# A change to a kernel

A Trainium2 kernel in Tile for eight cores. Each change is traced through the code before it is run; then its result is given, and at the end why.

## The inputs

From the reference program:

~~~python
kernel_name = 'mk_recurrent_d2_jaxref_r8_580015'
~~~

The reference program's inputs, by name, type and shape, before any split over the cores:

~~~text
L0_attn_x: bfloat16 [8, 512, 128]
L0_attn_Wq: bfloat16 [128, 1024]
L0_attn_Wk: bfloat16 [128, 1024]
L0_attn_Wv: bfloat16 [128, 1024]
L0_attn_pre_proj: bfloat16 [16, 16]
L0_attn_post_proj: bfloat16 [16, 16]
L0_attn_mem_k: bfloat16 [16, 16, 64]
L0_attn_mem_v: bfloat16 [16, 16, 64]
L0_attn_Wo: bfloat16 [1024, 128]
L0_attn_bo: bfloat16 [128]
L0_ffn_W1: bfloat16 [8, 128, 256]
L0_ffn_b1: bfloat16 [8, 256]
L0_ffn_W3: bfloat16 [8, 128, 256]
L0_ffn_b3: bfloat16 [8, 256]
L0_ffn_W2: bfloat16 [8, 256, 128]
L0_ffn_b2: bfloat16 [8, 128]
L0_ffn_Wg: bfloat16 [128, 8]
L0_ffn_bg: bfloat16 [8]
L0_ffn_Wf: bfloat16 [128, 128]
L0_ffn_bf: bfloat16 [128]
L1_attn_norm_w: bfloat16 [128]
L1_attn_norm_b: bfloat16 [128]
L1_attn_qkv_w: bfloat16 [384, 128]
L1_attn_qkv_b: bfloat16 [384]
L1_attn_proj_w: bfloat16 [128, 128]
L1_attn_proj_b: bfloat16 [128]
L1_ffn_Wr: bfloat16 [128, 8]
L1_ffn_W1: bfloat16 [8, 128, 512]
L1_ffn_b1: bfloat16 [8, 512]
L1_ffn_W2: bfloat16 [8, 512, 128]
L1_ffn_b2: bfloat16 [8, 128]
~~~

## The kernel

This version passes the check below. Parts that the changes do not touch are left out, as marked.

~~~python
import concourse.bass as bass
from concourse import mybir
F32 = mybir.dt.float32
F16 = mybir.dt.float16
BF = mybir.dt.bfloat16
ALU = mybir.AluOpType
ACT = mybir.ActivationFunctionType
AX = mybir.AxisListType
ALL = ("core_a", "core_b", "hbm")
SC = 1024.0
EPS = 1e-5
def input_shard_spec():
# ... lines 13 to 15 left out
def kernel(tc, ins, outs):
    nc = tc.nc
    ins = {k: v[:] for k, v in ins.items()}
    out = outs[0]
    pid = nc.scalar.partition_id()
    V, S, G, T = nc.vector, nc.scalar, nc.gpsimd, nc.tensor
    with tc.sbuf_pool(name="cst", bufs=1) as cst, tc.sbuf_pool(name="wrk", bufs=2) as wrk, tc.psum_pool(
        name="ps", bufs=1
    ) as ps, tc.manual_schedule():
        def big(dt=F32, n=512):
            return ps.tile([128, n], dt, name="big", tag="big", bufs=4)
        def pt(dt=F32, n=512):
            return ps.tile([128, n], dt, name="pt", tag="pt", bufs=3)
        def acc():
            return ps.tile([128, 512], F32, name="acc", tag="acc", bufs=1)
        def C(shape, dt, name, tag=None):
            return cst.tile(shape, dt, name=name, tag=tag or name)
        x_sb = C([128, 4, 128], BF, "x_sb")
        wqk = C([128, 2, 1024], BF, "wqk", "sh_qk")
        wq, wk = wqk[:, 0], wqk[:, 1]
        wv = C([128, 1024], BF, "wv")
        wo = C([128, 8, 128], BF, "wo")
        pre_o = C([16, 2], BF, "pre_o")
        postT_o = C([16, 2], BF, "postT_o")
        pf = C([16, 2, 16], BF, "pf")
        memkv = C([128, 2, 2, 64], BF, "memkv")
        wg = C([128, 8], BF, "wg")
        w13 = C([128, 2, 8, 256], BF, "w13", "sh_ct")
        w1, w3 = w13[:, 0], w13[:, 1]
        w2 = C([128, 16, 128], BF, "w2", "sh_d1")
        rows = C([64, 128], BF, "rows")
        brow = C([1, 128 * 3 + 8 + 384 + 1024], BF, "brow")
        o_bo, o_bf, o_pb, o_bg, o_qkv, o_b2 = 0, 128, 256, 384, 392, 776
        b2l0 = C([8, 128], BF, "b2l0")
        b1l1 = C([8, 512], BF, "b1l1")
        wf = C([128, 128], BF, "wf")
        qkvw = C([128, 3, 128], BF, "qkvw")
        projw = C([128, 128], BF, "projw")
        wr = C([128, 8], BF, "wr")
        w1b = C([128, 8, 512], BF, "w1b", "sh_w1b")
        w2b = C([128, 8, 4, 128], BF, "w2b")
# ... lines 57 to 82 stand in the diff
        ld(out=brow[:, o_bo : o_bo + 128], in_=ins["L0_attn_bo"].unsqueeze(0))
        ld(out=brow[:, o_bf : o_bf + 128], in_=ins["L0_ffn_bf"].unsqueeze(0))
        ld(out=wf[:], in_=ins["L0_ffn_Wf"])
        ld(out=qkvw[:], in_=ins["L1_attn_qkv_w"].rearrange("(r p) c -> p r c", p=128))
        ld(out=projw[:], in_=ins["L1_attn_proj_w"])
        ld(out=brow[:, o_pb : o_pb + 128], in_=ins["L1_attn_proj_b"].unsqueeze(0))
        ld(out=brow[:, o_qkv : o_qkv + 384], in_=ins["L1_attn_qkv_b"].unsqueeze(0))
        ld(out=wr[:], in_=ins["L1_ffn_Wr"])
        ld(out=brow[:, o_b2 : o_b2 + 1024], in_=ins["L1_ffn_b2"].rearrange("e c -> (e c)").unsqueeze(0))
        ld(out=b1l1[:], in_=ins["L1_ffn_b1"])
        ident = C([128, 128], F32, "ident")
        identb = C([128, 128], BF, "identb")
        identh = C([128, 128], F16, "identh")
        identk = C([128, 128], F16, "identk")
        cmask = C([128, 128], F16, "cmask")
        ones = C([128, 128], BF, "ones")
        ones32 = C([1, 128], F32, "ones32")
        ltri = C([128, 128], BF, "ltri")
        iota = C([128, 80], F32, "iota")
# ... lines 102 to 108 stand in the diff
        V.memset(mhalf[:], -0.5)
        G.memset(ident[:], 0.0)
        G.affine_select(
            out=ident[:], in_=ident[:], pattern=[[-1, 128]], compare_op=ALU.not_equal, fill=1.0, base=0, channel_multiplier=1
        )
        V.memset(ones[:], 1.0)
        V.memset(ones32[:], 1.0)
        V.memset(bd[:], 0.0)
# ... lines 117 to 122 stand in the diff
            return lambda: V.bn_aggr(dst, st[:])
        mv = C([128, 4, 2], F32, "mv")
        ag = [norm_stats(x_sb[:, b], mv[:, b]) for b in range(4)]
        for f in ag:
            f()
        rs = C([128, 4], F32, "rs")
        V.tensor_scalar(rs[:], mv[:, :, 1], EPS, None, op0=ALU.add)
        rstd = C([128, 4], F32, "rstd")
        G.tensor_tensor(rstd[:], rs[:], mhalf[:, 0:4], op=ALU.pow)
# ... lines 132 to 280 stand in the diff
        bvc = C([128, 1], F16, "bvc")
        pp2 = C([128, 2, 2, 16], F32, "pp2")
        kronk = C([128, 2, 16, 16], F32, "kronk")
        kronv = C([128, 2, 16, 16], F16, "kronv")
        tk = C([128, 2, 128], F32, "tk")
        zv = C([128, 2, 128], F16, "zv")
        rh = C([128, 16, 16], F16, "rh")
# ... lines 288 to 348 stand in the diff
        def y_one(k):
            p = big()
            r, o = k // 2, (k % 2) * 128
            mh, ml = every[:, r, o : o + 128], every[:, r, 256 + o : 384 + o]
            T.matmul(p[:], mh, xh[:], start=True, stop=False)
            T.matmul(p[:], mh, xl[:], start=False, stop=False)
            T.matmul(p[:], ml, xh[:], start=False, stop=True)
            S.copy(yh[:, k], p[:])
            V.tensor_tensor(yl[:, k], p[:], yh[:, k], op=ALU.subtract)
        def mem_d(b):
            p = pt()
            ib = slice(b * 128, b * 128 + 128)
            rhf, rlf = rh[:].rearrange("p k m -> p (k m)"), rl[:].rearrange("p k m -> p (k m)")
            T.matmul(p[:, 0:256], xh[:, ib], rhf, start=True, stop=False)
            T.matmul(p[:, 0:256], xh[:, ib], rlf, start=False, stop=False)
            T.matmul(p[:, 0:256], xl[:, ib], rhf, start=False, stop=True)
            cat[b] = wrk.tile([128, 16, 32], F32, name="cat", bufs=2)
            S.copy(cat[b][:, :, 8:24], p[:, 0:256].rearrange("p (k m) -> p k m", m=16))
        def u_quarter(jb, q):
            p = pt()
            T.matmul(p[:], xh[:, jb * 128 : jb * 128 + 128], every[:, 2 * q : 2 * q + 2, 512:768], start=True, stop=True)
            S.copy(u[:, jb, 4 * q : 4 * q + 4].rearrange("p h c -> p (h c)"), p[:])
        x1 = C([128, 4, 128], F32, "x1", "xn32")
# ... lines 372 to 377 left out
        CT = C([80, 8, 512], F16, "CT", "sh_ct")
        wr32 = C([128, 8], F32, "wr32")
        qkb32 = C([1, 256], F32, "qkb32")
        g0 = C([128, 4, 128], F32, "g0")
# ... lines 382 to 389 stand in the diff
            pv = p[:].rearrange("p (b c) -> p b c", b=4)
            S.activation(th[:], pv, ACT.Tanh, scale=0.5)
            yield
            V.scalar_tensor_tensor(g0[:], th[:], 1.0, pv, op0=ALU.add, op1=ALU.mult)
            yield
            t = pt(BF, 1024)
            T.transpose(t[:, 0:32], rows[32:64], identb[32:64, 32:64])
            for r in range(2):
                T.transpose(t[:, 128 + 128 * r : 256 + 128 * r], qkvw[:, r], identb[:])
            T.transpose(t[:, 384:512], projw[:], identb[:])
            yield
            S.copy(wqkT[:], t[:, 128:384])
            S.copy(projT[:], t[:, 384:512])
            V.tensor_copy(cols[:, 32:64], t[:, 0:32])
            G.tensor_copy(bvc[:], cols[:, 36:37])
            G.tensor_copy(wr32[:], wr[:])
            G.tensor_copy(qkb32[:], brow[:, o_qkv : o_qkv + 256])
            G.memset(ltri[:], 1.0)
            G.affine_select(
                out=ltri[:], in_=ltri[:], pattern=[[1, 128]], compare_op=ALU.is_gt, fill=0.0, base=0, channel_multiplier=-1
            )
            G.iota(iota[:], pattern=[[1, 80]], base=0, channel_multiplier=0, allow_small_or_imprecise_dtypes=True)
            G.tensor_copy(sel80[:], ident[0:8, 0:8].unsqueeze(2).to_broadcast([8, 8, 80]))
            yield
            for q in range(4):
                u_quarter(1, q)
                yield
        def u_bg(jb):
            for q in range(4):
                u_quarter(jb, q)
                yield
        def layer1_block(b, s_ps):
            bs = slice(b * 128, b * 128 + 128)
# ... lines 423 to 487 left out
            V.tensor_tensor(
                D1[:, b],
                po[:].unsqueeze(2).to_broadcast([128, 8, 80]),
                iota[:].unsqueeze(1).to_broadcast([128, 8, 80]),
                op=ALU.is_equal,
            )
            dp = wrk.tile([128, 8, 80], F16, name="dp")
            for q in range(4):
                yield
                G.tensor_tensor(
                    dp[:, 2 * q : 2 * q + 2],
                    D1[:, b, 2 * q : 2 * q + 2],
                    p1[:, 2 * q : 2 * q + 2].unsqueeze(2).to_broadcast([128, 2, 80]),
                    op=ALU.mult,
                )
            yield
            mt = pt(F16, 1024)
            for e in range(8):
                T.transpose(mt[0:80, e * 128 : e * 128 + 128], dp[:, e], identh[:])
            yield
# ... lines 508 to 520 stand in the diff
        dof = {}
        etile = {}
        plan = {}
        def at(step, phase, f):
            plan.setdefault((step, phase), []).append(f)
        def flush(step, phase):
# ... lines 527 to 588 stand in the diff
                    identh[:].unsqueeze(1).to_broadcast([128, k, 128]),
# ... lines 590 to 642 stand in the diff
            if b not in s_of:
                s_of[b] = acc()
                T.matmul(s_of[b][:, 0:128], ones[0:1, :], brow[:, o_bo : o_bo + 128], start=True, stop=False)
            f(s_of[b][:, 0:128], avcount[b] == avtotal[b] - 1)
            avcount[b] += 1
            if avcount[b] == avtotal[b]:
# ... lines 649 to 684 stand in the diff
        m = pt()
        for b in range(4):
            T.matmul(m[:, 0:128], qk[:, b, 0:128], qk[:, b, 128:256], start=(b == 0), stop=(b == 3))
        rsq = float(1.0 / (512.0**0.5))
        nm = C([128, 1], F32, "nm")
        V.tensor_reduce(nm[:], m[:, 0:128], axis=AX.X, op=ALU.max)
        V.tensor_scalar(nm[:], nm[:], -rsq, None, op0=ALU.mult)
        pe = C([128, 128], F32, "pe")
        psum_ = C([128, 1], F32, "psum_")
        S.activation(pe[:], m[:, 0:128], ACT.Exp, bias=nm[:], scale=rsq, accum_out=psum_[:])
        V.reciprocal(psum_[:], psum_[:])
        ph = C([128, 128], F16, "ph")
        V.tensor_scalar(ph[:], pe[:], psum_[:], None, op0=ALU.mult)
        m = pt()
        T.matmul(m[:, 0:128], ph[:], projT[:], start=True, stop=True)
        wp = C([128, 128], F16, "wp")
        S.copy(wp[:], m[:, 0:128])
# ... lines 702 to 709 left out
        for b in range(4):
            o = s1_ps[:, b * 128 : b * 128 + 128]
            bs = slice(b * 128, b * 128 + 128)
# ... lines 713 to 725 left out
        for k in range(4):
            for half in range(2):
                hp = big()
                T.matmul(hp[:, 0:320], b1l1[:, k * 128 : k * 128 + 128], se[:, 320 * half : 320 * half + 320], start=True, stop=True, skip_group_check=True)
                for e4 in range(4):
                    e = half * 4 + e4
                    T.matmul(
# ... lines 733 to 737 left out
                        skip_group_check=True,
# ... lines 739 to 744 left out
        for half in range(2):
            yp = yps[half]
            T.matmul(yp[0:80, :], ones[0:1, 0:80], brow[:, o_b2 + 512 * half : o_b2 + 512 * half + 512], start=True, stop=True, skip_group_check=True)
            for e4 in range(4):
                e = half * 4 + e4
                for k in range(4):
                    T.matmul(
# ... lines 752 to 756 left out
                        skip_group_check=True,
# ... lines 758 to 773 left out
        with tc.collective(replica_groups=[list(range(8))], shared_outs=[allx[:]], sems=1) as cc:
            (recv3,) = cc.sems
            cc.remote_dma_broadcast_einops(allx[:], x2[:], remote_sem=recv3, repeat="R p f -> S p R f")
            cc.wait_inc(recv3, 16, acquire=[allx[:]])
# ... lines 778 to 780 left out
~~~

## The check

Each version is built for the chip and then run in the instruction-level simulator with its race detector on. The run must end, and the outputs must be finite and agree with the reference within bounds. A version can fail by a data race, a semaphore race, a deadlock, NaN or inf, wrong values, a read of memory that it has not written, or a refusal by the build. The simulator fills memory that was never written with NaN and refuses most reads of bytes that still belong to an earlier tile. Tile gives a tile its slot at its first write; tiles of one tag take their slots in the order in which the code first writes them, while other ready work may be reordered; a deadlock over slots is found when the kernel is built. The race detector takes semaphore waits and drains, with what follows from them, as order. Queue order serves between TensorE's matmuls and transposes, except in the row-tile case below; on another engine it does not order a compute instruction's write after an earlier compute instruction's read, whatever the distance. It also counts as data races, when nothing orders them, two engines on one PSUM bank and 32-partition quadrant, reads included; two matmuls from different row tiles of one tiling mode into one bank and quadrant; and two Pool instructions in which different Q7 cores both read or both write the same 16 partitions, the cores being counted from each operand's start partition. A wait on an engine's compute instruction covers its earlier compute instructions. Most reads of SBUF or PSUM bytes last written under another tensor's name are refused, padding included.

## Change 1, to the kernel above

~~~diff
--- before.py
+++ after.py
@@ -57,26 +57,27 @@
         V.memset(rows[32:64], 0.0)
         ld = nc.sync.dma_start
         ld2 = nc.scalar.dma_start
+        lg_ = nc.gpsimd.dma_start
+        ld2(out=wk, in_=ins["L0_attn_Wk"])
         ld(out=x_sb[:], in_=ins["L0_attn_x"][0].rearrange("(b p) c -> p b c", p=128))
-        ld2(out=wk, in_=ins["L0_attn_Wk"])
         ld(out=wq, in_=ins["L0_attn_Wq"])
         ld2(out=pre_o[:], in_=ins["L0_attn_pre_proj"][:, bass.ds(pid * 2, 2)])
         ld2(out=postT_o[:], in_=ins["L0_attn_post_proj"][bass.ds(pid * 2, 2), :].rearrange("o k -> k o"))
+        ld(out=w1, in_=ins["L0_ffn_W1"].rearrange("e c h -> c e h"))
+        ld(out=rows[0:16], in_=ins["L0_ffn_b1"].rearrange("e (c p) -> (e c) p", p=128))
+        ld(out=rows[16:32], in_=ins["L0_ffn_b3"].rearrange("e (c p) -> (e c) p", p=128))
+        ld(out=w3, in_=ins["L0_ffn_W3"].rearrange("e c h -> c e h"))
+        ld(out=wg[:], in_=ins["L0_ffn_Wg"])
+        ld(out=brow[:, o_bg : o_bg + 8], in_=ins["L0_ffn_bg"].unsqueeze(0))
         ld(out=wv[:], in_=ins["L0_attn_Wv"])
         ld(out=wo[:], in_=ins["L0_attn_Wo"].rearrange("(c p) o -> p c o", p=128))
-        ld(out=wg[:], in_=ins["L0_ffn_Wg"])
-        ld(out=brow[:, o_bg : o_bg + 8], in_=ins["L0_ffn_bg"].unsqueeze(0))
-        ld(out=rows[0:16], in_=ins["L0_ffn_b1"].rearrange("e (c p) -> (e c) p", p=128))
-        ld(out=rows[16:32], in_=ins["L0_ffn_b3"].rearrange("e (c p) -> (e c) p", p=128))
-        ld(out=w1, in_=ins["L0_ffn_W1"].rearrange("e c h -> c e h"))
-        ld(out=w3, in_=ins["L0_ffn_W3"].rearrange("e c h -> c e h"))
+        ld(out=w2[:], in_=ins["L0_ffn_W2"].rearrange("e (k p) o -> p (e k) o", p=128))
         ld(out=b2l0[:], in_=ins["L0_ffn_b2"])
         for x, nm in enumerate(("L0_attn_mem_k", "L0_attn_mem_v")):
             for two in range(2):
                 ld(out=memkv[:, x, two], in_=ins[nm].rearrange("(c two) m d -> two c m d", two=2)[two])
         ld(out=pf[:, 0], in_=ins["L0_attn_pre_proj"])
         ld(out=pf[:, 1], in_=ins["L0_attn_post_proj"])
-        ld(out=w2[:], in_=ins["L0_ffn_W2"].rearrange("e (k p) o -> p (e k) o", p=128))
         ld(out=rows[32:33], in_=ins["L1_attn_norm_w"].unsqueeze(0))
         ld(out=rows[33:34], in_=ins["L1_attn_norm_b"].unsqueeze(0))
         ld(out=rows[34:37], in_=ins["L1_attn_qkv_b"].rearrange("(r p) -> r p", p=128))
@@ -102,7 +103,6 @@
         mhalf = C([128, 8], F32, "mhalf")
         sel64 = C([16, 16, 64], BF, "sel64")
         sel16 = C([16, 16, 16], BF, "sel16")
-        sel128 = C([8, 8, 128], F16, "sel128")
         sel80 = C([8, 8, 80], BF, "sel80")
         mask16 = C([128, 16], F32, "mask16")
         bd = C([128, 2, 8, 2, 16], BF, "bd")
@@ -117,6 +117,8 @@
         V.tensor_copy(identb[:], ident[:])
         V.tensor_copy(sel64[:], ident[0:16, 0:16].unsqueeze(2).to_broadcast([16, 16, 64]))
         S.preload_act_table(ACT.Exp)
+        G.tensor_copy(sel16[:], ident[0:16, 0:16].unsqueeze(2).to_broadcast([16, 16, 16]))
+        G.tensor_copy(identh[:], ident[:])
         def norm_stats(src, dst):
             st = wrk.tile([128, 6], F32, name="bnst", bufs=4)
             V.bn_stats(st[:], src)
@@ -132,149 +134,34 @@
         tk_ = pt(BF, 1024)
         for c in range(8):
             T.transpose(tk_[:, c * 128 : (c + 1) * 128], wk[:, c * 128 : (c + 1) * 128], identb[:])
-        tq_ = big(BF, 1024)
+        tq_ = pt(BF, 1024)
         for c in range(8):
             T.transpose(tq_[:, c * 128 : (c + 1) * 128], wq[:, c * 128 : (c + 1) * 128], identb[:])
         wqT = C([128, 8, 128], F32, "wqT")
         S.copy(wqT[:], tq_[:, 0:1024].rearrange("p (c a) -> p c a", a=128))
-        m = acc()
-        for c in range(8):
-            T.matmul(m[:, c * 2 : c * 2 + 2], sel64[:, 2 * c : 2 * c + 2].rearrange("p a b -> p (a b)"), pre_o[:], start=True, stop=True)
-            T.matmul(m[:, 16 + c * 2 : 18 + c * 2], sel64[:, 2 * c : 2 * c + 2].rearrange("p a b -> p (a b)"), postT_o[:], start=True, stop=True)
-        preP = C([128, 8, 2], F32, "preP")
-        V.tensor_scalar(preP[:], m[:, 0:16].rearrange("p (c o) -> p c o", o=2), SC * 0.125, None, op0=ALU.mult)
-        postP = C([128, 8, 2], F32, "postP")
-        V.tensor_copy(postP[:], m[:, 16:32].rearrange("p (c o) -> p c o", o=2))
-        wks = C([128, 8, 2, 128], F32, "wks", "sh_w1b")
+        V.tensor_reduce(mask16[:], ident[:].rearrange("p (g m) -> p m g", m=16), axis=AX.X, op=ALU.add)
         xn32 = C([128, 4, 128], F32, "xn32")
-        for c0 in range(0, 8, 4):
-            sl = slice(c0, c0 + 4)
-            V.tensor_tensor(
-                wks[:, sl],
-                tk_[:, c0 * 128 : c0 * 128 + 512].rearrange("p (c a) -> p c a", a=128).unsqueeze(2).to_broadcast([128, 4, 2, 128]),
-                preP[:, sl].unsqueeze(3).to_broadcast([128, 4, 2, 128]),
-                op=ALU.mult,
-            )
-            for b in range(c0 // 2, c0 // 2 + 2):
-                V.tensor_scalar(
-                    xn32[:, b], x_sb[:, b], mv[:, b, 0:1], rstd[:, b : b + 1], op0=ALU.subtract, op1=ALU.mult
-                )
+        for b in range(4):
+            V.tensor_scalar(xn32[:, b], x_sb[:, b], mv[:, b, 0:1], rstd[:, b : b + 1], op0=ALU.subtract, op1=ALU.mult)
         xh = C([128, 512], F16, "xh")
         xl = C([128, 512], F16, "xl")
-        mp = big()
-        for c in range(8):
-            T.matmul(mp[:, 0:256], wqT[:, c], wks[:, c].rearrange("p o b -> p (o b)"), start=(c == 0), stop=(c == 7))
-            if c == 3:
-                p = big()
-                for b in range(4):
-                    T.transpose(p[:, b * 128 : (b + 1) * 128], xn32[:, b], ident[:])
-                S.copy(xh[:], p[:, 0:512])
-                V.tensor_tensor(xl[:], p[:, 0:512], xh[:], op=ALU.subtract)
-        wos = C([128, 8, 2, 128], F16, "wos", "sh_ht")
-        for c0 in range(0, 8, 4):
-            sl = slice(c0, c0 + 4)
-            G.tensor_tensor(
-                wos[:, sl],
-                wo[:, sl].unsqueeze(2).to_broadcast([128, 4, 2, 128]),
-                postP[:, sl].unsqueeze(3).to_broadcast([128, 4, 2, 128]),
-                op=ALU.mult,
-            )
-        wvT = C([128, 8, 128], BF, "wvT")
-        tv_ = pt(BF, 1024)
-        for c in range(8):
-            T.transpose(tv_[:, c * 128 : (c + 1) * 128], wv[:, c * 128 : (c + 1) * 128], identb[:])
-        S.copy(wvT[:], tv_[:].rearrange("p (c a) -> p c a", a=128))
-        mine = C([128, 768], F16, "mine")
-        every = C([128, 8, 768], F16, "every", "sh_ev")
-        S.copy(mine[:, 0:256], mp[:, 0:256])
-        V.tensor_tensor(mine[:, 256:512], mp[:, 0:256], mine[:, 0:256], op=ALU.subtract)
-        p = pt()
-        for c in range(8):
-            T.matmul(p[:, 0:256], wvT[:, c], wos[:, c].rearrange("p o b -> p (o b)"), start=(c == 0), stop=(c == 7))
-        V.tensor_copy(mine[:, 512:768], p[:, 0:256])
+        p = big()
+        for b in range(4):
+            T.transpose(p[:, b * 128 : (b + 1) * 128], xn32[:, b], ident[:])
+        S.copy(xh[:], p[:])
+        V.tensor_tensor(xl[:], p[:], xh[:], op=ALU.subtract)
         G.memset(cmask[:], 0.0)
         G.affine_select(
             out=cmask[:], in_=cmask[:], pattern=[[-1, 128]], compare_op=ALU.is_ge, fill=-60000.0, base=0, channel_multiplier=1
         )
-        with tc.collective(replica_groups=[list(range(8))], shared_outs=[every[:]], sems=1) as cc:
-            (recv,) = cc.sems
-            cc.remote_dma_broadcast_einops(every[:], mine[:], remote_sem=recv, repeat="R p f -> S p R f")
-            V.tensor_copy(sel128[:], ident[0:8, 0:8].unsqueeze(2).to_broadcast([8, 8, 128]))
-            V.tensor_copy(identh[:], ident[:])
-            V.tensor_scalar(identk[:], ident[:], 1024.0, None, op0=ALU.mult)
-            V.tensor_copy(sel16[:], ident[0:16, 0:16].unsqueeze(2).to_broadcast([16, 16, 16]))
-            V.tensor_reduce(mask16[:], ident[:].rearrange("p (g m) -> p m g", m=16), axis=AX.X, op=ALU.add)
-            cols = C([128, 64], F32, "cols")
-            m = acc()
-            for b in range(4):
-                o = m[:, b * 8 : b * 8 + 8]
-                bs = slice(b * 128, b * 128 + 128)
-                T.matmul(o, xh[:, bs], wg[:], start=True, stop=False)
-                T.matmul(o, xl[:, bs], wg[:], start=False, stop=False)
-                T.matmul(o, ones[0:1, :], brow[:, o_bg : o_bg + 8], start=False, stop=True)
-            t = pt(BF, 1024)
-            T.transpose(t[:, 0:32], rows[0:32], identb[0:32, 0:32])
-            V.tensor_copy(cols[:, 0:32], t[:, 0:32])
-            lg = C([128, 4, 8], F32, "lg")
-            V.tensor_copy(lg[:], m[:, 0:32].rearrange("p (b e) -> p b e", e=8))
-            w0 = C([128, 4, 8], F32, "w0")
-            gmx = C([128, 4, 8], F32, "gmx")
-            gex = C([128, 4, 8], F32, "gex")
-            gsm = C([128, 4], F32, "gsm")
-            gse = C([128, 4, 8], F32, "gse")
-            for b in range(4):
-                V.max(gmx[:, b], lg[:, b])
-            V.tensor_tensor(gex[:], lg[:], gmx[:, :, 0:1].to_broadcast([128, 4, 8]), op=ALU.subtract)
-            S.activation(gex[:], gex[:], ACT.Exp)
-            V.tensor_tensor(gse[:], lg[:], gmx[:, :, 1:2].to_broadcast([128, 4, 8]), op=ALU.is_ge)
-            V.tensor_reduce(gsm[:], gex[:], axis=AX.X, op=ALU.add)
-            V.tensor_tensor(gse[:], gex[:], gse[:], op=ALU.mult)
-            V.reciprocal(gsm[:], gsm[:])
-            V.tensor_tensor(w0[:], gse[:], gsm[:].unsqueeze(2).to_broadcast([128, 4, 8]), op=ALU.mult)
-            m = acc()
-            for b in range(4):
-                T.transpose(m[0:8, b * 128 : b * 128 + 128], w0[:, b], ident[:])
-            wT = C([8, 512], F16, "wT")
-            V.tensor_copy(wT[:], m[0:8, :])
-            mx_ps = acc()
-            hws = []
-            def ffn_w2(i):
-                T.matmul(mx_ps[:], w2[:, i], hws[i][:], start=False, stop=(i == 15))
-            T.matmul(mx_ps[:], b2l0[:], wT[:], start=True, stop=False)
-            wb = None
-            pend = None
-            for i in range(16):
-                e, k = i // 2, i % 2
-                hp, hp3 = big(), big()
-                T.matmul(hp[:], w1[:, e, k * 128 : k * 128 + 128], xh[:], start=True, stop=True)
-                T.matmul(hp3[:], w3[:, e, k * 128 : k * 128 + 128], xh[:], start=True, stop=True)
-                if k == 0:
-                    wb_ps = pt()
-                    T.matmul(wb_ps[:], sel128[:, e], wT[:], start=True, stop=True)
-                if i >= 3:
-                    ffn_w2(i - 3)
-                t1 = wrk.tile([128, 512], F32, name="t1", bufs=2)
-                S.activation(t1[:], hp[:], ACT.Identity, bias=cols[:, i : i + 1])
-                if pend is not None:
-                    pend()
-                V.scalar_tensor_tensor(t1[:], hp3[:], cols[:, 16 + i : 17 + i], t1[:], op0=ALU.add, op1=ALU.mult)
-                if k == 0:
-                    wb = wrk.tile([128, 512], F16, name="wb", bufs=3)
-                    V.tensor_copy(wb[:], wb_ps[:])
-                def pend(t1=t1, wb=wb):
-                    hs = wrk.tile([128, 512], F16, name="hs", bufs=3)
-                    S.activation(hs[:], t1[:], ACT.Silu)
-                    hw = wrk.tile([128, 512], F16, name="hw", bufs=3)
-                    G.tensor_tensor(hw[:], hs[:], wb[:], op=ALU.mult)
-                    hws.append(hw)
-            pend()
-            for i in range(13, 16):
-                ffn_w2(i)
-            cc.wait_inc(recv, 16, acquire=[every[:]])
-        ld(out=w1b[:], in_=ins["L1_ffn_W1"].rearrange("e c h -> c e h"))
-        for e in range(8):
-            ld(out=w2b[:, e], in_=ins["L1_ffn_W2"][e].rearrange("(k p) o -> p k o", p=128))
-        mxT = C([128, 512], F16, "mxT")
+        cols = C([128, 64], F32, "cols")
+        preP = C([128, 8, 2], F32, "preP")
+        postP = C([128, 8, 2], F32, "postP")
+        wks = C([128, 8, 2, 128], F32, "wks", "sh_w1b")
+        wos = C([128, 8, 2, 128], F16, "wos", "sh_ht")
+        wvT = C([128, 8, 128], BF, "wvT")
+        mine = C([128, 768], F16, "mine")
+        every = C([128, 8, 768], F16, "every", "sh_ev")
         ppF = C([16, 2, 16], BF, "ppF")
         wqkT = C([128, 256], F32, "wqkT")
         projT = C([128, 128], BF, "projT")
@@ -288,61 +175,197 @@
         rl = C([128, 16, 16], F16, "rl")
         vm = C([128, 2, 128], F16, "vm")
         wqTb = C([128, 8, 128], BF, "wqTb")
-        G.tensor_copy(wqTb[:], wqT[:])
+        mixed = C([128, 4, 128], F32, "mixed")
+        mixT = C([128, 512], F16, "mixT")
+        w0 = C([128, 4, 8], F32, "w0")
+        wT = C([8, 512], F16, "wT")
+        def gates():
+            m = pt()
+            for b in range(4):
+                o = m[:, b * 8 : b * 8 + 8]
+                bs = slice(b * 128, b * 128 + 128)
+                T.matmul(o, xh[:, bs], wg[:], start=True, stop=False)
+                T.matmul(o, xl[:, bs], wg[:], start=False, stop=False)
+                T.matmul(o, ones[0:1, :], brow[:, o_bg : o_bg + 8], start=False, stop=True)
+            lg = C([128, 4, 8], F32, "lg")
+            V.tensor_copy(lg[:], m[:, 0:32].rearrange("p (b e) -> p b e", e=8))
+            gmx = C([128, 4, 8], F32, "gmx")
+            gex = C([128, 4, 8], F32, "gex")
+            gsm = C([128, 4], F32, "gsm")
+            gse = C([128, 4, 8], F32, "gse")
+            for b in range(4):
+                V.max(gmx[:, b], lg[:, b])
+            G.tensor_tensor(gex[:], lg[:], gmx[:, :, 0:1].to_broadcast([128, 4, 8]), op=ALU.subtract)
+            S.activation(gex[:], gex[:], ACT.Exp)
+            yield
+            V.tensor_tensor(gse[:], lg[:], gmx[:, :, 1:2].to_broadcast([128, 4, 8]), op=ALU.is_ge)
+            V.tensor_reduce(gsm[:], gex[:], axis=AX.X, op=ALU.add)
+            G.tensor_tensor(gse[:], gex[:], gse[:], op=ALU.mult)
+            yield
+            V.reciprocal(gsm[:], gsm[:])
+            G.tensor_tensor(w0[:], gse[:], gsm[:].unsqueeze(2).to_broadcast([128, 4, 8]), op=ALU.mult)
+            yield
+            m = pt()
+            for b in range(4):
+                T.transpose(m[0:8, b * 128 : b * 128 + 128], w0[:, b], ident[:])
+            V.tensor_copy(wT[:], m[0:8, :])
+            yield
+            m = pt()
+            for b in range(4):
+                T.matmul(m[:, b * 128 : b * 128 + 128], wT[:, b * 128 : b * 128 + 128], b2l0[:], start=True, stop=True)
+            S.copy(mixed[:].rearrange("p b o -> p (b o)"), m[:])
+        def fold():
+            mp = acc()
+            m = big()
+            for c in range(8):
+                sl = sel64[:, 2 * c : 2 * c + 2].rearrange("p a b -> p (a b)")
+                T.matmul(m[:, c * 2 : c * 2 + 2], sl, pre_o[:], start=True, stop=True)
+                T.matmul(m[:, 16 + c * 2 : 18 + c * 2], sl, postT_o[:], start=True, stop=True)
+            V.tensor_scalar(preP[:], m[:, 0:16].rearrange("p (c o) -> p c o", o=2), SC * 0.125, None, op0=ALU.mult)
+            V.tensor_copy(postP[:], m[:, 16:32].rearrange("p (c o) -> p c o", o=2))
+            yield
+            for c0 in (0, 4):
+                sl = slice(c0, c0 + 4)
+                V.tensor_tensor(
+                    wks[:, sl],
+                    tk_[:, c0 * 128 : c0 * 128 + 512].rearrange("p (c a) -> p c a", a=128).unsqueeze(2).to_broadcast([128, 4, 2, 128]),
+                    preP[:, sl].unsqueeze(3).to_broadcast([128, 4, 2, 128]),
+                    op=ALU.mult,
+                )
+                G.tensor_tensor(
+                    wos[:, sl],
+                    wo[:, sl].unsqueeze(2).to_broadcast([128, 4, 2, 128]),
+                    postP[:, sl].unsqueeze(3).to_broadcast([128, 4, 2, 128]),
+                    op=ALU.mult,
+                )
+                yield
+                for c in range(c0, c0 + 4):
+                    T.matmul(mp[:, 0:256], wqT[:, c], wks[:, c].rearrange("p o b -> p (o b)"), start=(c == 0), stop=(c == 7))
+            tv_ = pt(BF, 1024)
+            for c in range(8):
+                T.transpose(tv_[:, c * 128 : (c + 1) * 128], wv[:, c * 128 : (c + 1) * 128], identb[:])
+            yield
+            S.copy(wvT[:], tv_[:].rearrange("p (c a) -> p c a", a=128))
+            S.copy(mine[:, 0:256], mp[:, 0:256])
+            yield
+            V.tensor_tensor(mine[:, 256:512], mp[:, 0:256], mine[:, 0:256], op=ALU.subtract)
+            p = pt()
+            for c in range(8):
+                T.matmul(p[:, 0:256], wvT[:, c], wos[:, c].rearrange("p o b -> p (o b)"), start=(c == 0), stop=(c == 7))
+            yield
+            V.tensor_copy(mine[:, 512:768], p[:, 0:256])
+            cc.remote_dma_broadcast_einops(every[:], mine[:], remote_sem=recv, repeat="R p f -> S p R f")
+        def memory():
+            G.tensor_copy(wqTb[:], wqT[:])
+            t = pt(BF, 1024)
+            T.transpose(t[:, 0:128], memkv[:, 0].rearrange("p t d -> p (t d)"), identb[:])
+            T.transpose(t[:, 128:256], memkv[:, 1].rearrange("p t d -> p (t d)"), identb[:])
+            T.transpose(t[0:16, 768:784], pf[:, 1], identb[0:16, 0:16])
+            yield
+            G.tensor_copy(ppF[:, 0], pf[:, 0])
+            V.tensor_copy(ppF[:, 1], t[0:16, 768:784])
+            for w in range(2):
+                V.tensor_copy(
+                    bd[64 * w : 64 * w + 64, :, :, w],
+                    t[64 * w : 64 * w + 64, 0:256].rearrange("p (x c m) -> p x c m", x=2, m=16),
+                )
+            yield
+            m = pt()
+            for w in range(2):
+                for g in range(2):
+                    T.matmul(
+                        m[:, 32 * w + 16 * g : 32 * w + 16 * g + 16],
+                        sel16[:, 8 * g : 8 * g + 8].rearrange("p a b -> p (a b)"),
+                        ppF[:, w],
+                        start=True,
+                        stop=True,
+                    )
+            p = pt()
+            for c in range(8):
+                o = 32 * (c % 4)
+                oc = (c // 4) * 128
+                T.matmul(p[o : o + 32, oc : oc + 128], bd[:, 0, c].rearrange("p t m -> p (t m)"), wqTb[:, c], start=True, stop=True, tile_position=(0, o))
+                T.matmul(p[o : o + 32, 256 + oc : 384 + oc], bd[:, 1, c].rearrange("p t m -> p (t m)"), wo[:, c], start=True, stop=True, tile_position=(0, o))
+            yield
+            V.tensor_scalar(pp2[:, 0], m[:, 0:32].rearrange("p (g k) -> p g k", g=2), SC * 0.125, None, op0=ALU.mult)
+            V.tensor_copy(pp2[:, 1], m[:, 32:64].rearrange("p (g k) -> p g k", g=2))
+            S.copy(tk[:], p[:, 0:256].rearrange("p (g a) -> p g a", g=2))
+            S.copy(zv[:], p[:, 256:512].rearrange("p (g a) -> p g a", g=2))
+            yield
+            for g in range(2):
+                for w, kr in enumerate((kronk, kronv)):
+                    G.tensor_tensor(
+                        kr[:, g],
+                        pp2[:, w, g].unsqueeze(2).to_broadcast([128, 16, 16]),
+                        mask16[:].unsqueeze(1).to_broadcast([128, 16, 16]),
+                        op=ALU.mult,
+                    )
+                yield
+            yield
+            p = pt()
+            for g in range(2):
+                T.matmul(p[:, 0:256], tk[:, g], kronk[:, g].rearrange("p k m -> p (k m)"), start=(g == 0), stop=(g == 1))
+            for q in range(2):
+                for g in range(2):
+                    T.matmul(p[:, 256 + q * 128 : 384 + q * 128], kronv[:, g, 8 * q : 8 * q + 8].rearrange("p k m -> p (k m)"), zv[:, g], start=(g == 0), stop=(g == 1))
+            yield
+            S.copy(rh[:].rearrange("p k m -> p (k m)"), p[:, 0:256])
+            S.copy(vm[:], p[:, 256:512].rearrange("p (g a) -> p g a", g=2))
+            V.tensor_tensor(rl[:].rearrange("p k m -> p (k m)"), p[:, 0:256], rh[:].rearrange("p k m -> p (k m)"), op=ALU.subtract)
+        bg = []
+        def run_bg(k):
+            for gen in list(bg[:k]):
+                try:
+                    next(gen)
+                except StopIteration:
+                    bg.remove(gen)
         t = pt(BF, 1024)
-        T.transpose(t[:, 0:128], memkv[:, 0].rearrange("p t d -> p (t d)"), identb[:])
-        T.transpose(t[:, 128:256], memkv[:, 1].rearrange("p t d -> p (t d)"), identb[:])
-        T.transpose(t[0:16, 768:784], pf[:, 1], identb[0:16, 0:16])
-        V.tensor_copy(ppF[:, 0], pf[:, 0])
-        V.tensor_copy(ppF[:, 1], t[0:16, 768:784])
-        for w in range(2):
-            V.tensor_copy(
-                bd[64 * w : 64 * w + 64, :, :, w],
-                t[64 * w : 64 * w + 64, 0:256].rearrange("p (x c m) -> p x c m", x=2, m=16),
-            )
-        S.copy(mxT[:], mx_ps[:])
-        m = acc()
-        for w in range(2):
-            for g in range(2):
-                T.matmul(
-                    m[:, 32 * w + 16 * g : 32 * w + 16 * g + 16],
-                    sel16[:, 8 * g : 8 * g + 8].rearrange("p a b -> p (a b)"),
-                    ppF[:, w],
-                    start=True,
-                    stop=True,
-                )
-        V.tensor_copy(pp2[:], m[:, 0:64].rearrange("p (w g k) -> p w g k", w=2, g=2))
-        for g in range(2):
-            V.scalar_tensor_tensor(
-                kronk[:, g],
-                pp2[:, 0, g].unsqueeze(2).to_broadcast([128, 16, 16]),
-                SC * 0.125,
-                mask16[:].unsqueeze(1).to_broadcast([128, 16, 16]),
-                op0=ALU.mult,
-                op1=ALU.mult,
-            )
-            V.tensor_tensor(
-                kronv[:, g],
-                pp2[:, 1, g].unsqueeze(2).to_broadcast([128, 16, 16]),
-                mask16[:].unsqueeze(1).to_broadcast([128, 16, 16]),
-                op=ALU.mult,
-            )
-        p = pt()
-        for c in range(8):
-            o = 32 * (c % 4)
-            T.matmul(p[o : o + 32, (c // 4) * 128 : (c // 4) * 128 + 128], bd[:, 0, c].rearrange("p t m -> p (t m)"), wqTb[:, c], start=True, stop=True, tile_position=(0, o))
-            T.matmul(p[o : o + 32, 256 + (c // 4) * 128 : 384 + (c // 4) * 128], bd[:, 1, c].rearrange("p t m -> p (t m)"), wo[:, c], start=True, stop=True, tile_position=(0, o))
-        S.copy(tk[:], p[:, 0:256].rearrange("p (g a) -> p g a", g=2))
-        S.copy(zv[:], p[:, 256:512].rearrange("p (g a) -> p g a", g=2))
-        p = pt()
-        for g in range(2):
-            T.matmul(p[:, 0:256], tk[:, g], kronk[:, g].rearrange("p k m -> p (k m)"), start=(g == 0), stop=(g == 1))
-        for q in range(2):
-            for g in range(2):
-                T.matmul(p[:, 256 + q * 128 : 384 + q * 128], kronv[:, g, 8 * q : 8 * q + 8].rearrange("p k m -> p (k m)"), zv[:, g], start=(g == 0), stop=(g == 1))
-        S.copy(rh[:].rearrange("p k m -> p (k m)"), p[:, 0:256])
-        S.copy(vm[:], p[:, 256:512].rearrange("p (g a) -> p g a", g=2))
-        V.tensor_tensor(rl[:].rearrange("p k m -> p (k m)"), p[:, 0:256], rh[:].rearrange("p k m -> p (k m)"), op=ALU.subtract)
+        T.transpose(t[:, 0:32], rows[0:32], identb[0:32, 0:32])
+        V.tensor_copy(cols[:, 0:32], t[:, 0:32])
+        with tc.collective(replica_groups=[list(range(8))], shared_outs=[every[:]], sems=1) as cc:
+            (recv,) = cc.sems
+            bg = [gates(), fold()]
+            hs = {}
+            t1s = {}
+            def ffn_silu(i):
+                hs[i] = wrk.tile([128, 512], F16, name="hs", bufs=4)
+                S.activation(hs[i][:], t1s[i][:], ACT.Silu)
+            def ffn_out(e):
+                y = pt()
+                for b in range(4):
+                    bs = slice(b * 128, b * 128 + 128)
+                    for k in range(2):
+                        T.matmul(y[:, bs], hs[2 * e + k][:, bs], w2[:, 2 * e + k], start=(k == 0), stop=(k == 1))
+                for b in range(4):
+                    V.scalar_tensor_tensor(
+                        mixed[:, b], y[:, b * 128 : b * 128 + 128], w0[:, b, e : e + 1], mixed[:, b], op0=ALU.mult, op1=ALU.add
+                    )
+            run_bg(2)
+            for i in range(16):
+                e, k = i // 2, i % 2
+                hp, hp3 = big(), big()
+                T.matmul(hp[:], w1[:, e, k * 128 : k * 128 + 128], xh[:], start=True, stop=True)
+                T.matmul(hp3[:], w3[:, e, k * 128 : k * 128 + 128], xh[:], start=True, stop=True)
+                t1 = t1s[i] = wrk.tile([128, 512], F32, name="t1", bufs=3)
+                S.activation(t1[:], hp[:], ACT.Identity, bias=cols[:, i : i + 1])
+                if i >= 1:
+                    ffn_silu(i - 1)
+                V.scalar_tensor_tensor(t1[:], hp3[:], cols[:, 16 + i : 17 + i], t1[:], op0=ALU.add, op1=ALU.mult)
+                if i >= 5 and i % 2:
+                    ffn_out((i - 5) // 2)
+                if i == 4:
+                    bg.append(memory())
+                run_bg(2)
+            ffn_silu(15)
+            for e in (6, 7):
+                ffn_out(e)
+            while bg:
+                run_bg(2)
+            cc.wait_inc(recv, 16, acquire=[every[:]])
+        V.tensor_scalar(identk[:], ident[:], 1024.0, None, op0=ALU.mult)
+        ld(out=w1b[:], in_=ins["L1_ffn_W1"].rearrange("e c h -> c e h"))
+        for e in range(8):
+            ld(out=w2b[:, e], in_=ins["L1_ffn_W2"][e].rearrange("(k p) o -> p k o", p=128))
         yh = C([128, 16, 512], F16, "yh")
         yl = C([128, 16, 512], F16, "yl")
         u = C([128, 4, 16, 128], F16, "u")
@@ -382,8 +405,13 @@
         def setup_bg():
             p = pt()
             for b in range(4):
+                T.transpose(p[:, b * 128 : b * 128 + 128], mixed[:, b], ident[:])
+            S.copy(mixT[:], p[:])
+            yield
+            p = pt()
+            for b in range(4):
                 o = p[:, b * 128 : b * 128 + 128]
-                T.matmul(o, mxT[:, b * 128 : b * 128 + 128], wf[:], start=True, stop=False)
+                T.matmul(o, mixT[:, b * 128 : b * 128 + 128], wf[:], start=True, stop=False)
                 T.matmul(o, ones[0:1, :], brow[:, o_bf : o_bf + 128], start=False, stop=True)
             yield
             th = C([128, 4, 128], F32, "th0")
@@ -508,13 +536,11 @@
             for q in range(2):
                 S.copy(CT[:, 4 * q : 4 * q + 4, bs], mt[0:80, 512 * q : 512 * q + 512].rearrange("p (e t) -> p e t", e=4))
                 yield
-        units = [(b, h) for b in range(4) for h in range(16)]
-        NU = len(units)
         PER = (4, 2, 1, 1)
-        AHEAD = 3
+        steps = [(b, h) for b in range(4) for h in range(0, 16, PER[b])]
+        NS = len(steps)
         cat = {}
-        bg = [setup_bg(), u_bg(2), u_bg(3)]
-        dtile = {}
+        bg.extend([setup_bg(), u_bg(2), u_bg(3)])
         atile = {}
         s_of = {}
         amt = {}
@@ -527,62 +553,71 @@
             for f in plan.pop((step, phase), []):
                 f()
         def emit_d(n):
-            b, h = units[n]
+            b, h0 = steps[n]
             W = 128 * (b + 1)
             ib = slice(b * 128, b * 128 + 128)
-            if h % PER[b] == 0:
-                dtile[b] = big()
-            dt_ = dtile[b]
-            base = W * (h % PER[b])
-            d = dof[n] = dt_[:, base : base + W]
-            T.matmul(d, yh[:, h, ib], xh[:, 0:W], start=True, stop=False, skip_group_check=True)
-            T.matmul(d, yh[:, h, ib], xl[:, 0:W], start=False, stop=False, skip_group_check=True)
-            T.matmul(d, yl[:, h, ib], xh[:, 0:W], start=False, stop=False, skip_group_check=True)
-            T.matmul(dt_[:, base + b * 128 : base + W], identk[:], cmask[:], start=False, stop=True, skip_group_check=True)
-            V.max(cat[b][:, h, 0:8], d)
+            dt_ = dof[n] = big()
+            for i in range(PER[b]):
+                d = dt_[:, i * W : i * W + W]
+                h = h0 + i
+                T.matmul(d, yh[:, h, ib], xh[:, 0:W], start=True, stop=False, skip_group_check=True)
+                T.matmul(d, yh[:, h, ib], xl[:, 0:W], start=False, stop=False, skip_group_check=True)
+                T.matmul(d, yl[:, h, ib], xh[:, 0:W], start=False, stop=False, skip_group_check=True)
+                T.matmul(dt_[:, i * W + b * 128 : i * W + W], identk[:], cmask[:], start=False, stop=True, skip_group_check=True)
+            for i in range(PER[b]):
+                V.max(cat[b][:, h0 + i, 0:8], dt_[:, i * W : i * W + W])
         def emit_top(n):
-            b, h = units[n]
+            b, h0 = steps[n]
             W = 128 * (b + 1)
+            P = PER[b]
             ct = cat[b]
-            V.max(ct[:, h, 24:32], ct[:, h, 0:24])
-            nb_ = wrk.tile([128, 1], F32, name="nb_", bufs=6)
-            G.tensor_scalar(nb_[:], ct[:, h, 24:25], -1.0 / SC, None, op0=ALU.mult)
+            for h in range(h0, h0 + P):
+                V.max(ct[:, h, 24:32], ct[:, h, 0:24])
+            nb_ = wrk.tile([128, P], F32, name=f"nb{P}", bufs=4)
+            G.tensor_scalar(nb_[:], ct[:, h0 : h0 + P, 24], -1.0 / SC, None, op0=ALU.mult)
             def exp():
                 e16 = etile[n] = wrk.tile([128, 512], F16, name="e16", bufs=3)
-                S.activation(e16[:, 0:W], dof[n], ACT.Exp, bias=nb_[:], scale=1.0 / SC)
+                for i in range(P):
+                    S.activation(e16[:, i * W : i * W + W], dof[n][:, i * W : i * W + W], ACT.Exp, bias=nb_[:, i : i + 1], scale=1.0 / SC)
             at(n + 1, "exp", exp)
             at(n + 2, "mask", lambda: emit_mask(n))
-            if n % 4 == 3:
-                emit_group(n // 4, n)
+            if (h0 + P) % 4 == 0:
+                emit_group(n)
         def emit_mask(n):
-            b, h = units[n]
+            b, h0 = steps[n]
             W = 128 * (b + 1)
-            if n % 4 == 0:
-                atile[n // 4] = wrk.tile([128, 4, 512], F16, name="A", bufs=3)
-            V.scalar_tensor_tensor(
-                atile[n // 4][:, n % 4, 0:W], dof[n], cat[b][:, h, 31:32], etile[n][:, 0:W], op0=ALU.is_ge, op1=ALU.mult
-            )
-        def emit_group(g, n0):
-            b, h = units[4 * g]
+            if h0 % 4 == 0:
+                atile[b, h0 // 4] = wrk.tile([128, 4, 512], F16, name="A", bufs=3)
+            A = atile[b, h0 // 4]
+            for i in range(PER[b]):
+                V.scalar_tensor_tensor(
+                    A[:, h0 % 4 + i, 0:W],
+                    dof[n][:, i * W : i * W + W],
+                    cat[b][:, h0 + i, 31:32],
+                    etile[n][:, i * W : i * W + W],
+                    op0=ALU.is_ge,
+                    op1=ALU.mult,
+                )
+        def emit_group(n0):
+            b = steps[n0][0]
+            per = PER[b]
+            h = steps[n0][1] + per - 4
             ct = cat[b][:, h : h + 4]
             te = wrk.tile([128, 4, 24], F32, name="te", bufs=2)
             den = wrk.tile([128, 4], F32, name="den", bufs=3)
             dg = wrk.tile([128, 4, 128], F16, name="dg", bufs=3)
             mk = wrk.tile([128, 4, 16], F32, name="mk", bufs=2)
             if h % 8 == 0:
-                amt[g // 2] = wrk.tile([128, 8, 16], F16, name="am", bufs=2)
-            am = amt[g // 2]
+                amt[b, h // 8] = wrk.tile([128, 8, 16], F16, name="am", bufs=2)
+            am = amt[b, h // 8]
             hh = h % 8
             G.tensor_tensor(te[:], ct[:, :, 8:32], ct[:, :, 24:25].to_broadcast([128, 4, 24]), op=ALU.subtract)
             at(n0 + 1, "exp", lambda: S.activation(te[:], te[:], ACT.Exp, scale=1.0 / SC))
             at(n0 + 2, "v0", lambda: V.tensor_reduce(den[:], te[:, :, 16:24], axis=AX.X, op=ALU.add))
             at(n0 + 2, "v1", lambda: V.reciprocal(den[:], den[:]))
-            at(
-                n0 + 3,
-                "v0",
-                lambda: V.tensor_tensor(mk[:], ct[:, :, 8:24], ct[:, :, 31:32].to_broadcast([128, 4, 16]), op=ALU.is_ge),
-            )
-            per = PER[b]
+            def late():
+                V.tensor_tensor(mk[:], ct[:, :, 8:24], ct[:, :, 31:32].to_broadcast([128, 4, 16]), op=ALU.is_ge)
+            at(n0 + 2, "v0", late)
             def dgs(i, k):
                 G.tensor_tensor(
                     dg[:, i : i + k],
@@ -590,53 +625,49 @@
                     den[:, i : i + k].unsqueeze(2).to_broadcast([128, k, 128]),
                     op=ALU.mult,
                 )
-            k = min(per, 2)
-            for i in range(0, 4, k):
-                at(n0 + 2 + i // k, "g", lambda i=i: dgs(i, k))
-            at(n0 + 4, "g", lambda: G.tensor_tensor(mk[:], mk[:], te[:, :, 0:16], op=ALU.mult))
-            at(
-                n0 + 5,
-                "g",
-                lambda: G.tensor_tensor(am[:, hh : hh + 4], mk[:], den[:].unsqueeze(2).to_broadcast([128, 4, 16]), op=ALU.mult),
-            )
+            def am1():
+                G.tensor_tensor(mk[:], mk[:], te[:, :, 0:16], op=ALU.mult)
+            def am2():
+                G.tensor_tensor(am[:, hh : hh + 4], mk[:], den[:].unsqueeze(2).to_broadcast([128, 4, 16]), op=ALU.mult)
             for i in range(0, 4, per):
-                step = n0 + (4 if per == 4 else 3 + i // per)
-                at(step, "t", lambda i=i, step=step: emit_t(g, list(range(i, i + per)), dg, step))
+                at(n0 + 3 + i // per, "g", lambda i=i: dgs(i, per))
+                at(n0 + 4 + i // per, "t", lambda i=i: emit_t(b, h, i, dg, n0 + 4 + i // per))
+            at(n0 + 3 + (b >= 2), "g", am1)
+            at(n0 + 3 + 2 * (b >= 2), "g", am2)
             if h % 8 == 4:
-                at(n0 + 6, "t", lambda: emit_mem(g, am, n0 + 6))
-        def emit_mem(g, am, step):
-            b, h = units[4 * g]
+                sm = n0 + 5 + 2 * (b >= 2)
+                at(sm, "t", lambda: emit_mem(b, h, am, sm))
+        def emit_mem(b, h, am, step):
             p = pt(F16, 1024)
             T.transpose(p[:, 0:128], am[:].rearrange("p h m -> p (h m)"), identh[:])
             amT = wrk.tile([128, 128], F16, name="amT")
             S.copy(amT[:], p[:, 0:128])
             def av(sp, last):
                 T.matmul(sp, amT[:], vm[:, h // 8], start=False, stop=last)
-            at(step + 2, "av", lambda: emit_av(b, av))
-        def emit_t(g, heads, dg, step):
-            b, h = units[4 * g]
+            at(step + 1 + (b >= 2), "av", lambda: emit_av(b, av))
+        def emit_t(b, h, i0, dg, step):
             W = 128 * (b + 1)
-            A = atile[g]
+            A = atile[b, h // 4]
             p = pt()
-            for i, h4 in enumerate(heads):
+            P = PER[b]
+            for i in range(P):
                 for jb in range(b + 1):
                     o = i * W + jb * 128
-                    T.matmul(p[:, o : o + 128], A[:, h4, jb * 128 : 128 + jb * 128], dg[:, h4], start=True, stop=True)
+                    T.matmul(p[:, o : o + 128], A[:, i0 + i, jb * 128 : 128 + jb * 128], dg[:, i0 + i], start=True, stop=True)
             aT = wrk.tile([128, 512], F16, name="aT", bufs=4)
-            n_ = W * len(heads)
-            S.copy(aT[:, 0:n_], p[:, 0:n_])
+            S.copy(aT[:, 0 : W * P], p[:, 0 : W * P])
             def av(sp, last):
-                for i, h4 in enumerate(heads):
+                for i in range(P):
                     for jb in range(b + 1):
                         o = i * W + jb * 128
                         T.matmul(
                             sp,
                             aT[:, o : o + 128],
-                            u[:, jb, h + h4],
+                            u[:, jb, h + i0 + i],
                             start=False,
-                            stop=(last and i == len(heads) - 1 and jb == b),
+                            stop=(last and i == P - 1 and jb == b),
                         )
-            at(step + 2, "av", lambda: emit_av(b, av))
+            at(step + 1 + (b >= 2), "av", lambda: emit_av(b, av))
         avcount = {b: 0 for b in range(4)}
         avtotal = {b: 16 // PER[b] + 2 for b in range(4)}
         def emit_av(b, f):
@@ -649,36 +680,33 @@
                 l1 = layer1_block(b, s_of[b][:, 0:128])
                 next(l1)
                 bg.append(l1)
-        def run_bg(k):
-            for gen in list(bg[:k]):
-                try:
-                    next(gen)
-                except StopIteration:
-                    bg.remove(gen)
         mem_d(0)
-        for k in range(AHEAD):
+        for k in range(4):
             y_one(k)
         for q in range(4):
             u_quarter(0, q)
         n = 0
-        while n < NU or plan:
+        while n < NS or plan:
             flush(n, "v0")
-            if n < NU:
-                b, h = units[n]
-                if b == 0 and h + AHEAD < 16:
-                    y_one(h + AHEAD)
-                if h == 12 and b < 3:
+            if n < NS:
+                b, h = steps[n]
+                emit_d(n)
+                if b < 3 and h == 16 - max(4, PER[b]):
                     mem_d(b + 1)
-                emit_d(n)
             flush(n, "t")
             flush(n, "exp")
+            flush(n, "g")
             flush(n, "mask")
-            if n < NU:
+            if n < NS:
                 emit_top(n)
+                if b == 0:
+                    for k in range(h + 4, min(h + 8, 16)):
+                        y_one(k)
             flush(n, "v1")
-            flush(n, "g")
             flush(n, "av")
-            run_bg(1 if n < 24 else 2)
+            b = steps[min(n, NS - 1)][0]
+            for _ in range((3, 2, 1, 1)[b]):
+                run_bg(1 if b < 2 else 2)
             n += 1
         while bg:
             run_bg(len(bg))
~~~

### Trace

1. The diff, hunk by hunk.
- Loads: reordered on `ld`. `lg_` is defined and no printed line uses it.
- `sel128` goes. `sel16` and `identh` are now written early on GpSimd.
- Setup: `tq_` moves from `big` to `pt`. The gate, fold and memory work become the generators `gates`, `fold` and `memory`. The FFN weights W2 output per token into `mixed`. `hs` gets 4 slots and `t1` gets 3; `wb` and `hw` go.
- `identk` is written after the collective.
- `setup_bg` transposes `mixed` into `mixT`.
- Attention: steps of `PER[b]` heads replace units. Phases are renumbered, with tags `nb4`, `nb2`, `nb1`, `te`, `den`, `dg`, `mk`, `am`, `A`, `aT`, `big`, `pt`, `acc`.

2. Space. `wb` and `hw` free 6 KiB per partition; `t1` and `hs` add 3 KiB. `mixed` plus `mixT` equal `mxT` plus `sel128`. The total falls. PSUM stays 4 + 3 + 1 = 8 banks.

3. Are the generators consumed before their results are read?
- `gates` yields four times: the call before the loop, then i=0, 1, 2. It ends at i=3 with `mixed` written.
- `ffn_out(0)` comes at i=5, so `w0` and `mixed` exist.
- `fold` makes `mine[:, 512:768]` and the broadcast at i=5, and `cc.wait_inc(recv, 16, ...)` follows after the loop. One broadcast meets one wait.
- `memory` starts at i=4 and ends at i=12, before `mem_d(0)` reads `rh` and `rl`.
- `setup_bg` needs 11 calls and steps 0 to 3 give 12, so `g0`, `bvc` and `u[:, 1]` are ready before layer 1 of block 0.

4. Does the `pt` tag deadlock on `tk_`? `tk_`, `tq_` and `t` take three slots, and the fourth tile is `m` in `gates`. `tk_` is freed only by the second `wks` multiply, after `V.tensor_copy(lg[:], ...)`. Strict rotation would lock here, but slots come from a free pool. The passing version agrees: its first `dt_` outlives later `y_one` tiles of the same tag. `tq_` is freed by `S.copy(wqT[:], ...)`, so `m` takes that slot. Later peaks are p, t, y at i=5 and m, p, y at i=7, three each. This closes.

5. PSUM groups. In `ffn_out` each 128-column group finishes k=0 and k=1 before the next `start=True`, and in `emit_d` each head ends with the `identk` matmul before the next head starts. The Trainium skill's PSUM page says that a start clears bits and not data, so finished groups keep their sums. GpSimd's operands (`lg`, `gmx`, `pp2`, `mask16`, `wo`, `postP` among them) are all SBUF, so its ban from PSUM is respected.

6. Values. `mixed` starts as `wT`ᵀ·`b2l0` and gains `w0[:, b, e]` times `y`, which equals the weighted hidden path. `mixT` is its transpose, as `wf` needs. `kronk` carries `SC * 0.125` through `pp2[:, 0]`. This agrees with before.

7. `hs` with 4 slots. At i=5 `ffn_silu(4)` writes the fifth tile while `ffn_out(0)`, the reader of `hs[0]`, is traced later. Is that a cycle? The reader runs on TensorE and needs `hs[0]`, `hs[1]`, `w2` and a free `pt` slot. Nothing queued behind `ffn_silu(4)` on ScalarE feeds it, so TensorE can release the slot. The same holds at i=7.

8. `big` in attention: at step n, tiles n-2, n-1 and n are live, three of four, until the mask at step n frees n-2. The `y_one` tiles come after that mask. `acc`: block 0's last av is at step 9 and block 1's first at step 10. The layer 1 lines that read it are left out.

9. `te` with `bufs=2`. For b=0, `PER` is 4, so `(h0 + P) % 4 == 0` holds at every step and `emit_group` runs at n0 = 0, 1, 2, 3.
- Its first write is `G.tensor_tensor(te[:], ct[:, :, 8:32], ...)`, in `emit_top` at step n0.
- Its last read is `am1`, `G.tensor_tensor(mk[:], mk[:], te[:, :, 0:16], op=ALU.mult)`, planned by `at(n0 + 3 + (b >= 2), "g", am1)`, which is step n0+3.
- Group 0: written at step 0, last read at step 3. Group 1: steps 1 to 4. Group 2: first written at step 2, while groups 0 and 1 still hold both slots.

Formerly groups were four units apart and `am1` came at n0+4, so two slots were enough.

10. Can the slot be freed? The third `te` write waits for `am1` of group 0. Both are GpSimd instructions, and the code places `am1` one step later on the same queue. Under `tc.manual_schedule()` with code order kept, GpSimd waits on its own later instruction. The Trainium skill's TensorE page gives GpSimdE strict FIFO, so hardware cannot pass it. The only exit is a scheduler that hoists `am1` ahead. `am1` would be ready: its `mk` comes from VectorE at step 2 "v0" and its exponent from step 1. How far the manual schedule permits that hoist is not in the printed lines. Group 3 meets the same inversion with group 1.

11. Remaining tags.
- `mk`: written n0+2, freed n0+3, two live.
- `den`: the same span within three.
- `dg`: n0+3 to n0+4.
- `A`: n0+2 to n0+4, and "t" is flushed before "mask".
- `am`: block 0's first tile lives steps 3 to 6, the second 5 to 8.
- For b=1, groups are two steps apart and "g" is flushed before `emit_top`, so `te` fits. For b≥2 they are four apart.

12. Weighing. Values, groups, semaphores and generator order hold. The one fault found is `te`: three tiles live in two slots, with write and release both on GpSimd in the wrong code order. Unless ready work on that queue is hoisted, the build should find a slot deadlock. The forecast is a deadlock, with real doubt on the scheduler's freedom.

Verdict before the run: it deadlocks (chance of passing: 45 in 100).

### Result

The version deadlocked.

~~~text
concourse.bass_interp.DeadlockException: Deadlock detected!
Tile te_931 (needed by I-936, InstTensorTensor from kernel.py::614) is waiting for a slot of tag 'te' (without tag= or offset=, a tile's tag is its name) of pool 'wrk' (bufs=2); all of that tag's slots are held by te_766, te_846.
If the tiles on a line above must be live at the same time, raise bufs= for their tag or give some of them another tag.
Core 0, ins I-1005, InstActivation from kernel.py::615 deadlocked waiting for instruction I-936, InstTensorTensor from kernel.py::614 to complete in instruction I-1005
Core 0, ins I-1006, InstTensorTensor from kernel.py::622 deadlocked waiting for instruction I-936, InstTensorTensor from kernel.py::614 to start in instruction I-1006
Core 0, ins I-1007, InstTensorTensor from kernel.py::629 deadlocked waiting for instruction I-1006, InstTensorTensor from kernel.py::622 to start in instruction I-1007
Core 0, ins I-1008, InstTensorTensor from kernel.py::631 deadlocked waiting for instruction I-1007, InstTensorTensor from kernel.py::629 to complete in instruction I-1008
Core 0, ins I-1019, InstTensorScalarPtr from kernel.py::577 deadlocked waiting for instruction I-1008, InstTensorTensor from kernel.py::631 to start in instruction I-1019
Core 0, ins I-1024, InstTensorTensor from kernel.py::614 deadlocked waiting for instruction I-1019, InstTensorScalarPtr from kernel.py::577 to start in instruction I-1024
Core 0, ins I-1024, InstTensorTensor from kernel.py::614 deadlocked waiting for instruction I-936, InstTensorTensor from kernel.py::614 to start in instruction I-1024
Core 0, ins I-1028, InstTensorCopy from kernel.py::393 deadlocked waiting for instruction I-1005, InstActivation from kernel.py::615 to start in instruction I-1028
Core 0, ins I-1031, InstTensorCopy from kernel.py::393 deadlocked waiting for instruction I-1028, InstTensorCopy from kernel.py::393 to start in instruction I-1031
Core 0, ins I-1032, InstTensorReduce from kernels/tile_own_4aa
~~~

## Trying a fix

Steps 9 and 10 found it: te_766 and te_846 are groups 0 and 1, te_931 is group 2, written by I-936. I-1007 is group 0's am1, behind I-936 through I-1006. The message is cut. A third slot keeps the new step timing.

~~~diff
--- before.py
+++ after.py
@@ -604,5 +604,5 @@
             h = steps[n0][1] + per - 4
             ct = cat[b][:, h : h + 4]
-            te = wrk.tile([128, 4, 24], F32, name="te", bufs=2)
+            te = wrk.tile([128, 4, 24], F32, name="te", bufs=3)
             den = wrk.tile([128, 4], F32, name="den", bufs=3)
             dg = wrk.tile([128, 4, 128], F16, name="dg", bufs=3)
~~~

With three slots, group 2 writes te at once, and group 3's write at step 3 follows group 0's am1, since "g" is flushed before emit_top. The slot costs 384 bytes per partition, well under what wb and hw freed. The other printed tags fit their counts. The remaining risk is a slot or a race in left-out lines of layer 1, or past the cut of the message; it is moderate. Chance of passing: 83 in 100.

The patched version passed the check.

The run confirms that three slots suffice in the simulator; the patched version was not run on a chip. It cures the fault for the check, adds no order, keeps the change whole and gives up 384 bytes per partition. Another place, not run, is `at(n0 + 3 + (b >= 2), "g", am1)`: for blocks 0 and 1 the multiply could stand at `n0 + 2`, since `late` and the exponent are earlier and "g" is flushed before `emit_top`.

## Why change 1 failed

The deciding rule comes from the message: a tile waits for a slot of its tag, and under `tc.manual_schedule()` an instruction behind the waiting write on the same engine is not moved ahead of it. Before the change, groups came four units apart, so the last reader of `te`, the multiply into `mk` at n0+4, met at most two tiles.

On a chip. The build stops while the instructions are being ordered, so no program exists and nothing reaches a chip.

The trace in hindsight. The forecast was right, and steps 9 and 10 decided it. The doubt left open there, how far the schedule "permits that hoist", is settled by the message: the waiting write was not passed. That doubt rested on builder behaviour not printed.

Step 11 gives the spans of `mk`, `den`, `dg` and `A` without naming a block. They are right for block 0 and false as general counts. The last reader of `mk` is `am2`, at `n0 + 3 + 2 * (b >= 2)`: n0+3 for blocks 0 and 1, n0+5 for blocks 2 and 3. `dgs` reads `den` up to n0+4 in block 1 and n0+6 in blocks 2 and 3. `emit_t` reads `dg` and `A` up to n0+5 in block 1 and n0+7 in blocks 2 and 3, and `A` is first written at n0+1 and n0-1. Groups are then two and four steps apart, so each tag still fits its slots.

Step 8 stopped at left-out layer 1 lines. The patched version passed with no slot count raised but that of `te`, so no second fault lay behind the first.

To carry over. When a change shortens the distance in steps between successive tiles of one tag, or lengthens the span of a tile, recount from first write to last planned read how many are live against `bufs=`, and see whether the releasing instruction stands behind the waiting write on the same engine, or depends through other engines on one that does.
